# A change to a kernel

A Trainium2 kernel in Tile for eight cores. Each change is traced through the code before it is run; then its result is given, and at the end why.

## The inputs

From the reference program:

~~~python
kernel_name = 'mk_seq_postln_d1_jaxref_r4_3f31a7'
_drawn_inputs = setup_float32
def setup_float32(seed: int=0):
    np.random.seed(seed)
    _w = jnp.asarray
    def _L0_attn_setup():
        import math
        import jax, jax.numpy as jnp
        import numpy as np
        NUM_HEADS = 32
        HIDDEN = 1024
        HEAD_DIM = HIDDEN // NUM_HEADS
        NEG_INF = -1e+30
        def _alibi_slopes(n: int) -> jnp.ndarray:
            cp2 = 2 ** math.floor(math.log2(n))
            base = 2.0 ** (-2.0 ** (-(math.log2(cp2) - 3)))
            slopes = base ** np.arange(1, cp2 + 1, dtype=np.float64)
            if cp2 != n:
                extra_base = 2.0 ** (-2.0 ** (-(math.log2(2 * cp2) - 3)))
                rem = min(cp2, n - cp2)
                extra = extra_base ** np.arange(1, 1 + 2 * rem, 2, dtype=np.float64)
                slopes = np.concatenate([slopes, extra])
            return jnp.asarray(slopes, dtype=jnp.float32)
        key = jax.random.key(0)
        k1, k2, k3 = jax.random.split(key, 3)
        B, S = (2, 512)
        hidden_states = jax.random.normal(k1, (B, S, HIDDEN), dtype=jnp.float32)
        Wqkv = jax.random.normal(k2, (HIDDEN, NUM_HEADS * HEAD_DIM + 2 * HEAD_DIM), dtype=jnp.float32) * 0.02
        Wo = jax.random.normal(k3, (HIDDEN, HIDDEN), dtype=jnp.float32) * 0.02
        return {'hidden_states': hidden_states, 'Wqkv': Wqkv, 'Wo': Wo}
    _L0_attn_in = _L0_attn_setup()
    def _L0_ffn_setup():
        import jax, jax.numpy as jnp
        import numpy as np
        GROUP_SIZE = 128
        QMAX = 7.0
        QMIN = -8.0
        def quantize_dequantize(w):
            out_f, in_f = w.shape
            wg = w.reshape(out_f, in_f // GROUP_SIZE, GROUP_SIZE)
            absmax = jnp.max(jnp.abs(wg), axis=-1, keepdims=True)
            scale = absmax / QMAX
            safe_scale = jnp.where(scale > 0, scale, 1.0)
            q = jnp.clip(jnp.round(wg / safe_scale), QMIN, QMAX)
            wq = q * scale
            return wq.reshape(out_f, in_f)
        key = jax.random.key(0)
        k1, k2, k3 = jax.random.split(key, 3)
        B, S, D_IN, D_OUT = (4, 512, 1024, 1024)
        x = jax.random.normal(k1, (B, S, D_IN), dtype=jnp.float32)
        weight = jax.random.normal(k2, (D_OUT, D_IN), dtype=jnp.float32) * 0.02
        bias = jax.random.normal(k3, (D_OUT,), dtype=jnp.float32) * 0.02
        return {'x': x, 'weight': weight, 'bias': bias}
    _L0_ffn_in = _L0_ffn_setup()
    _d = {'L0_attn_hidden_states': _L0_attn_in['hidden_states'], 'L0_attn_Wqkv': _L0_attn_in['Wqkv'], 'L0_attn_Wo': _L0_attn_in['Wo'], 'L0_ffn_weight': _L0_ffn_in['weight'], 'L0_ffn_bias': _L0_ffn_in['bias']}
    _x0 = _d['L0_attn_hidden_states']
    _d['L0_attn_hidden_states'] = jax.random.normal(jax.random.fold_in(jax.random.key(0), 1), (4, 1024, 1024), dtype=_x0.dtype)
    del _x0
    return _d
def setup_float32(seed=0):
    import zlib
    import numpy as np
    out = dict(_drawn_inputs(seed))
    spreads = {}
    factors = {'L0_ffn_bias': 3.407}
    for name, (base, spread) in spreads.items():
        noise = np.random.default_rng([zlib.crc32(name.encode()), seed]).standard_normal(out[name].shape)
        drawn = base * np.exp(spread * noise) if base else spread * noise
        out[name] = jnp.asarray(drawn.astype(out[name].dtype))
    for name, factor in factors.items():
        out[name] = (out[name] * factor).astype(out[name].dtype)
    return out
def setup_inputs():
    return {k: jnp.asarray(v).astype(jnp.bfloat16) for k, v in setup_float32(0).items()}
~~~

## The kernel

This version passes the check below.

~~~python
import math
import ml_dtypes
import numpy as np
import concourse.bass as bass
from concourse import mybir
from concourse.libnrt import PhysicalAddress, get_dma_mask_from_physical, logical_to_physical_core_id
AF = mybir.ActivationFunctionType
ALU = mybir.AluOpType
AX = mybir.AxisListType
ET = mybir.EngineType
BF = mybir.dt.bfloat16
F32 = mybir.dt.float32
I32 = mybir.dt.int32
H = 1024
NHEAD = 32
D = 32
EPS = 1e-5
MAGIC = 12582912.0
NAUG = 3
def input_shard_spec():
    return {
        "L0_attn_hidden_states": (("core_a", "core_b"), None, None),
        "L0_ffn_weight": (("core_a", "core_b", "hbm"), None),
    }
def _slopes():
    base = 2.0 ** (-(2.0 ** (-(math.log2(NHEAD) - 3))))
    return base ** np.arange(1, NHEAD + 1, dtype=np.float64)
def _split(v, n):
    out, rem = [], np.asarray(v, np.float64)
    for _ in range(n):
        p = rem.astype(np.float32).astype(ml_dtypes.bfloat16)
        out.append(p)
        rem = rem - p.astype(np.float64)
    return out
def _tables():
    bf = ml_dtypes.bfloat16
    p = np.arange(128)
    i = np.arange(64)
    par_tab = np.zeros((2, 128, 256), bf)
    for par in range(2):
        own = (p[:64, None] <= i[None, :])
        oth = (p[:64, None] <= i[None, :]) if par == 1 else (p[:64, None] < i[None, :])
        m = np.concatenate([own, oth], 0).astype(np.float32)
        par_tab[par, :, 0:128] = np.concatenate([m, m], 1).astype(bf)
        kloc = np.concatenate([2 * p[:64], 2 * p[:64] + 1 - 2 * par]).astype(np.float32)
        for r in range(4):
            par_tab[par, 32 * r, 128:256] = kloc.astype(bf)
            par_tab[par, 32 * r + 1, 128:256] = kloc.astype(bf)
            par_tab[par, 32 * r + 2:32 * r + 5, 128:256] = bf(1.0)
    s = _slopes()
    t = np.arange(512)
    am = np.zeros((4, 5, NAUG, 512), bf)
    for h in range(4 * NAUG):
        g, r = divmod(h, 4)
        c = max(0.0, 127.0 * s[h] - 60.0)
        hi, lo = _split(np.full(512, s[h]), 2)
        am[r, 0, g], am[r, 1, g] = hi, lo
        shi = hi.astype(np.float64) + lo.astype(np.float64)
        v = _split(-2.0 * shi * t - c, 3)
        for k in range(3):
            am[r, 2 + k, g] = v[k]
    sel = np.zeros((8, 128, 8), np.float32)
    for r in range(8):
        sel[r, :, r] = 1.0
    eh = np.zeros((2, 128, 8, NHEAD - 4 * NAUG), np.float32)
    for par in range(2):
        kloc = np.concatenate([2 * p[:64] + par, 2 * p[:64] + 1 - par])
        k = kloc[:, None] + 128 * np.arange(8)[None, :]
        eh[par] = np.exp(s[None, None, 4 * NAUG:] * (k[:, :, None] - 512.0))
    return eh.reshape(2, 128, -1), par_tab, am.reshape(4, 5, NAUG * 512), np.eye(128, dtype=np.float32).astype(bf), sel
def kernel(tc, ins, outs):
    nc = tc.nc
    x = ins["L0_attn_hidden_states"]
    wqkv = ins["L0_attn_Wqkv"]
    wo = ins["L0_attn_Wo"]
    wf = ins["L0_ffn_weight"]
    bf_ = ins["L0_ffn_bias"]
    out = outs[0]
    eh_np, par_np, am_np, id_np, sel_np = _tables()
    par_d = nc.inline_tensor(par_np, name="partab")
    am_d = nc.inline_tensor(am_np, name="alitab")
    eh_d = nc.inline_tensor(eh_np, name="ehtab")
    id_d = nc.inline_tensor(id_np, name="identab")
    sel_d = nc.inline_tensor(sel_np, name="seltab")
    SC = D ** -0.5
    pid = nc.sync.partition_id()
    par = pid & 1
    with (
        tc.sbuf_pool(name="wts", bufs=1) as wp,
        tc.sbuf_pool(name="work", bufs=2) as wk,
        tc.psum_pool(name="ps_s", bufs=3) as pss,
        tc.psum_pool(name="ps_g", bufs=2) as psg,
    ):
        xo = [wp.tile([128, H], BF, name=f"xo{j}") for j in range(4)]
        xv = x[0].rearrange("(c two) h -> c two h", two=2)
        wkv = wp.tile([128, 8, 64], BF, name="wkv")
        wq = wp.tile([128, 8, H], BF, name="wq")
        wos = wp.tile([128, 8, H], BF, name="wos")
        ident = wp.tile([128, 128], BF, name="ident")
        ptab = wp.tile([128, 256], BF, name="ptab")
        am = wp.tile([128, NAUG, 512], BF, name="am")
        eh = wp.tile([128, 8, NHEAD - 4 * NAUG], F32, name="eh")
        vh = wp.tile([128, 8, NHEAD - 4 * NAUG, 33], BF, name="vh")
        sel = wp.tile([128, 8], F32, name="sel")
        wsh = wk.tile([128, 8, 128], BF, name="wsh", tag="rq")
        bb = wp.tile([128, H], BF, name="bb")
        wqv = wqkv[:, :].rearrange("(t p) n -> p t n", p=128)
        nc.scalar.dma_start(out=ident[:], in_=id_d[:, :])
        for j in range(4):
            nc.sync.dma_start(out=xo[j][:], in_=xv[128 * j:128 * j + 128, bass.ds(par, 1), :])
            if j == 0:
                nc.sync.dma_start(out=wkv[:], in_=wqv[:, :, H:H + 64])
        nc.sync.dma_start(out=wq[:, :, 0:256], in_=wqv[:, :, 0:256])
        nc.sync.dma_start(out=ptab[:], in_=par_d[bass.ds(par, 1), :, :])
        for r in range(4):
            nc.scalar.dma_start(out=am[32 * r:32 * r + 5, :, :], in_=am_d[r])
        nc.sync.dma_start(out=eh[:], in_=eh_d[bass.ds(par, 1), :, :])
        nc.sync.dma_start(out=sel[:], in_=sel_d[bass.ds(pid, 1), :, :])
        ones = wp.tile([128, 1], BF, name="ones")
        nc.vector.memset(ones[:], 1.0)
        dum = wp.tile([128, 1], F32, name="dum")
        nc.vector.memset(dum[:], 1.0)
        nc.scalar.activation(dum[:], dum[:], AF.Exp)
        def rsqrt(y, v):
            yi, t = y.bitcast(I32), wk.tile([128, 2], F32, name="nwt")
            nc.vector.tensor_single_scalar(yi, v.bitcast(I32), 1, op=ALU.logical_shift_right)
            nc.vector.tensor_scalar(out=yi, in0=yi, scalar1=-1.0, scalar2=float(0x5F3759DF), op0=ALU.mult, op1=ALU.add)
            for _ in range(3):
                nc.vector.scalar_tensor_tensor(out=t[:, 0:1], in0=y, scalar=v, in1=y, op0=ALU.mult, op1=ALU.mult)
                nc.vector.tensor_scalar(out=t[:, 1:2], in0=t[:, 0:1], scalar1=-0.5, scalar2=1.5, op0=ALU.mult, op1=ALU.add)
                nc.vector.tensor_tensor(out=y, in0=y, in1=t[:, 1:2], op=ALU.mult)
        vv = wp.tile([128, 8, 32], BF, name="vv")
        krv = wk.tile([128, 8, 64], BF, name="krv", tag="rT")
        wall = wp.tile([128, 8, 8, 128], BF, name="wall")
        every = [wp.tile([128, 8, H], BF, name=f"every{j}") for j in range(4)]
        fin = xo
        xT = wp.tile([128, 8, 512], BF, name="xT")
        kt = wp.tile([128, 8, 128], BF, name="kt")
        va = wp.tile([128, 8, 33], BF, name="va")
        qt = [wp.tile([128, 512], BF, name=f"qt{g}") for g in range(8)]
        NP = 3
        pt = [wp.tile([128, 4, H], BF, name=f"pt{i}") for i in range(NP)]
        for i in range(NP):
            nc.gpsimd.memset(pt[i][:, :, 0:64], 0.0)
        nc.gpsimd.memset(va[:, :, 32:33], 1.0)
        with tc.collective(replica_groups=[list(range(8))], shared_outs=[krv[:], vv[:], wall[:]] + [e[:] for e in every], sems=14) as cc, tc.manual_schedule(engines={ET.PE}):
            k_sem, w_sem, v_sem = cc.sems[0], cc.sems[1], cc.sems[6]
            wk4 = wk.tile([128, 8, 4, 32], BF, name="wk4", tag="aT")
            nc.vector.tensor_copy(wk4[:], wkv[:, :, None, 0:32].broadcast_to([128, 8, 4, 32]))
            kvp = pss.tile([128, 2, 512], F32, name="kvp", tag="s")
            vps = kvp[0:64, 1, 0:256].rearrange("p (a b) -> p a b", a=8)
            def kvproj(j):
                for t in range(8):
                    nc.tensor.matmul(kvp[:, 0, 128 * j:128 * j + 128], wk4[:, t, :, :].rearrange("p a b -> p (a b)"), xT[:, t, 128 * j:128 * j + 128], start=(j == 0 and t == 0), stop=(t == 7), skip_group_check=True)
            def vproj():
                for kb in range(8):
                    for t in range(8):
                        nc.tensor.matmul(vps[:, kb, :], xT[:, t, 64 * kb:64 * kb + 64], wkv[:, t, 32:64], start=(kb == 0 and t == 0), stop=(t == 7), skip_group_check=True)
            for j in range(4):
                tp = psg.tile([128, 8, 128], BF, name="tp", tag="gen")
                for t in range(8):
                    nc.tensor.transpose(tp[:, t, :], xo[j][:, 128 * t:128 * t + 128], ident[:])
                eng = nc.vector.tensor_copy if j % 2 == 0 else nc.scalar.copy
                eng(xT[:, :, 128 * j:128 * j + 128], tp[:])
                if j > 0:
                    kvproj(j - 1)
            kvproj(3)
            vproj()
            kto = wk.tile([128, 8, 64], BF, name="kto", tag="rT")
            nc.vector.tensor_scalar(out=kto[:], in0=kvp[:, 0, :].rearrange("p (a b) -> p a b", a=8), scalar1=SC, scalar2=None, op0=ALU.mult)
            nc.scalar.copy(vv[0:64], vps)
            nc.vector.tensor_copy(kt[:, :, 0:64], kto[:])
            for arm in tc.SwitchCoreId([ET.Pool], n=128):
                dst = PhysicalAddress.from_phys(logical_to_physical_core_id(arm.logical ^ 1))
                mask = get_dma_mask_from_physical(arm.pa.phys, dst.phys)
                n = bin(get_dma_mask_from_physical(dst.phys, arm.pa.phys)).count("1")
                cc.remote_dma(krv[:], kto[:], remote_sem=k_sem, pid=dst.pnc, routing_id=dst.rid, dma_engine_mask=mask)
                cc.remote_dma(vv[64:128], vv[0:64], remote_sem=v_sem, pid=dst.pnc, routing_id=dst.rid, dma_engine_mask=mask)
                cc.wait_inc(k_sem, n, acquire=[krv[:]])
                cc.wait_inc(v_sem, n, acquire=[vv[64:128]])
            nc.vector.tensor_copy(kt[:, :, 64:128], krv[:])
            nc.gpsimd.tensor_copy(va[:, :, 0:32], vv[:])
            for h0 in range(256, 1024, 256):
                nc.vector.tensor_copy(wq[:, 0:1, h0:h0 + 1], krv[:, 0:1, 0:1])
                nc.sync.dma_start(out=wq[:, :, h0:h0 + 256], in_=wqv[:, :, h0:h0 + 256])
            nc.vector.tensor_copy(wsh[:, 0:1, 0:1], krv[:, 0:1, 0:1])
            nc.sync.dma_start(out=wsh[:], in_=wf[:, :].rearrange("p (g i) -> p g i", g=8))
            nc.vector.tensor_copy(wos[:, 0:1, 0:1], krv[:, 0:1, 0:1])
            nc.sync.dma_start(out=wos[:], in_=wo[:, :].rearrange("(t p) n -> p t n", p=128))
            nc.sync.dma_start(out=bb[:], in_=bf_[None, :].broadcast_to([128, H]))
            def qproj(g):
                st = {}
                def piece(t):
                    if t == 0:
                        st["qp"] = psg.tile([128, 512], F32, name="qp", tag="gen")
                    nc.tensor.matmul(st["qp"][:], wq[:, t, 128 * g:128 * g + 128], xT[:, t, :], start=(t == 0), stop=(t == 7))
                    if t == 7:
                        nc.vector.tensor_copy(qt[g][:], st["qp"][:])
                return [(0.263, lambda t=t: piece(t)) for t in range(8)]
            for _, f in qproj(0) + qproj(1):
                f()
            for g in range(NAUG, 8):
                h0 = 4 * (g - NAUG)
                nc.gpsimd.tensor_tensor(out=vh[:, :, h0:h0 + 4, :], in0=va[:, :, None, :].broadcast_to([128, 8, 4, 33]), in1=eh[:, :, h0:h0 + 4, None].broadcast_to([128, 8, 4, 33]), op=ALU.mult)
            def wprep():
                amx = wk.tile([128, 8], F32, name="amx", bufs=1)
                nc.vector.tensor_reduce(out=amx[:], in_=wsh[:], axis=AX.X, op=ALU.max, apply_absolute_value=True)
                scl = wk.tile([128, 8], F32, name="scl", bufs=1)
                nc.vector.tensor_scalar(out=scl[:], in0=amx[:], scalar1=1.0 / 7.0, scalar2=None, op0=ALU.mult)
                saf = wk.tile([128, 8], F32, name="saf", bufs=1)
                nc.vector.tensor_scalar(out=saf[:], in0=scl[:], scalar1=0.0, scalar2=None, op0=ALU.is_le)
                nc.vector.tensor_tensor(out=saf[:], in0=saf[:], in1=scl[:], op=ALU.add)
                nc.vector.reciprocal(saf[:], saf[:])
                wf32 = wk.tile([128, 8, 128], F32, name="wf32", tag="u")
                nc.gpsimd.tensor_tensor(out=wf32[:], in0=wsh[:], in1=saf[:, :, None].broadcast_to([128, 8, 128]), op=ALU.mult)
                nc.vector.tensor_scalar(out=wf32[:], in0=wf32[:], scalar1=MAGIC, scalar2=MAGIC, op0=ALU.add, op1=ALU.subtract)
                nc.vector.tensor_scalar(out=wf32[:], in0=wf32[:], scalar1=7.0, scalar2=-8.0, op0=ALU.min, op1=ALU.max)
                nc.gpsimd.tensor_tensor(out=wf32[:], in0=wf32[:], in1=scl[:, :, None].broadcast_to([128, 8, 128]), op=ALU.mult)
                ws = wk.tile([128, 1], F32, name="ws", bufs=1)
                nc.vector.tensor_reduce(out=ws[:], in_=wf32[:], axis=AX.XY, op=ALU.add)
                nc.vector.tensor_scalar(out=ws[:], in0=ws[:], scalar1=-1.0 / H, scalar2=-1.0 / H, op0=ALU.mult, op1=ALU.add)
                idw = wk.tile([128, 8, 128], F32, name="idw", tag="u")
                nc.gpsimd.tensor_tensor(out=idw[:], in0=ident[:, None, :].broadcast_to([128, 8, 128]), in1=sel[:, :, None].broadcast_to([128, 8, 128]), op=ALU.mult)
                wc = wk.tile([128, 8, 128], BF, name="wc", tag="aT")
                nc.vector.scalar_tensor_tensor(out=wc[:], in0=wf32[:], scalar=ws[:, 0:1], in1=idw[:], op0=ALU.add, op1=ALU.add)
                wtp = psg.tile([128, 8, 128], BF, name="wtp", tag="gen")
                for t in range(8):
                    nc.tensor.transpose(wtp[:, t, :], wc[:, t, :], ident[:])
                wT = wk.tile([128, H], BF, name="wT", tag="rT")
                nc.vector.tensor_copy(wT[:], wtp[:].rearrange("p a b -> p (a b)"))
                inc = cc.remote_dma_broadcast_einops(wall[:].rearrange("p r i o -> p r (i o)"), wT[:], remote_sem=w_sem, repeat="R p f -> S p R f")
                cc.wait_inc(w_sem, inc, acquire=[wall[:]])
            npt = [0]
            def attention(j, g, at):
                P = pt[npt[0] % NP]
                npt[0] += 1
                blocks = [(2 * j + 1, 64, 64)] + [(kb, 0, 128) for kb in range(2 * j, -1, -1)]
                units, cur, width = [], [], 0
                for b in blocks:
                    if width + b[2] > 512:
                        units.append(cur)
                        cur, width = [], 0
                    cur.append(b)
                    width += b[2]
                units.append(cur)
                def scores(u, col):
                    n = sum(b[2] for b in u)
                    sp = [pss.tile([128, 2, 512], F32, name="sp", tag="s") for _ in range(2)]
                    o = 0
                    for bi, (kb, c0, w) in enumerate(u):
                        c = 128 * j + c0
                        for r in range(4):
                            nc.tensor.matmul(sp[r // 2][:, r % 2, o:o + w], kt[32 * r:32 * r + 32, kb, :], qt[g][32 * r:32 * r + 32, c:c + w], start=(bi == 0), stop=(g >= NAUG), skip_group_check=True)
                        if g < NAUG:
                            for r in range(4):
                                nc.tensor.matmul(sp[r // 2][:, r % 2, o:o + w], ptab[32 * r:32 * r + 5, 128:256], am[32 * r:32 * r + 5, g, c - 64 * kb:c - 64 * kb + w], start=False, stop=True, skip_group_check=True)
                        o += w
                    for a in range(2):
                        nc.scalar.activation(P[:, 2 * a:2 * a + 2, col:col + n], sp[a][:, :, 0:n], AF.Exp)
                    if col == 64:
                        nc.vector.tensor_tensor(out=P[:, :, 64:192], in0=P[:, :, 64:192], in1=ptab[:, None, 0:128].broadcast_to([128, 4, 128]), op=ALU.mult)
                nb = len(blocks)
                st = {}
                def pvs(b0, b1):
                    if b0 == 0:
                        st["pv"] = psg.tile([128, 4, 33], F32, name="pv", tag="gen")
                    pv = st["pv"]
                    for r in range(4):
                        for bi in range(b0, b1):
                            kb = blocks[bi][0]
                            mv = va[:, kb, :] if g < NAUG else vh[:, kb, 4 * (g - NAUG) + r, :]
                            nc.tensor.matmul(pv[:, r, :], P[:, r, 128 * bi:128 * bi + 128], mv, start=(r == 0 and bi == 0), stop=(bi == nb - 1), skip_group_check=True)
                    if b1 == nb:
                        rc = wk.tile([128, 4, 1], F32, name="rc", bufs=3)
                        nc.vector.reciprocal(rc[:], pv[:, :, 32:33])
                        nc.vector.tensor_tensor(out=at[:, g, :].rearrange("p (r d) -> p r d", r=4), in0=pv[:, :, 0:32], in1=rc[:].broadcast_to([128, 4, 32]), op=ALU.mult)
                steps, col, b0 = [], 64, 0
                for u in units:
                    steps.append((lambda u=u, col=col: scores(u, col), lambda b0=b0, b1=b0 + len(u): pvs(b0, b1)))
                    col += sum(b[2] for b in u)
                    b0 += len(u)
                return steps, P
            def post(j, at):
                st = {}
                def tr():
                    tp = psg.tile([128, 8, 128], BF, name="atp", tag="gen")
                    for t in range(8):
                        nc.tensor.transpose(tp[:, t, :], at[:, t, :], ident[:])
                    st["aT"] = wk.tile([128, 8, 128], BF, name="aT")
                    nc.vector.tensor_copy(st["aT"][:], tp[:])
                    st["rT"] = wk.tile([128, 8, 128], BF, name="rT")
                    st["rq"] = wk.tile([128, 8, 128], BF, name="rq")
                def wo_b(ho):
                    if ho % 4 == 0:
                        st["rp"] = psg.tile([128, 4, 128], F32, name="rp", tag="gen")
                    rp = st["rp"]
                    for t in range(8):
                        nc.tensor.matmul(rp[:, ho % 4, :], wos[:, t, 128 * ho:128 * ho + 128], st["aT"][:, t, :], start=(t == 0), stop=(t == 7), skip_group_check=True)
                    if ho % 4 == 3:
                        sl = slice(ho - 3, ho + 1)
                        nc.vector.tensor_tensor(out=st["rT"][:, sl, :], in0=rp[:], in1=xT[:, sl, 128 * j:128 * j + 128], op=ALU.add)
                        nc.gpsimd.tensor_tensor(out=st["rq"][:, sl, :], in0=st["rT"][:, sl, :], in1=st["rT"][:, sl, :], op=ALU.mult)
                def stats():
                    sp_ = psg.tile([128, 2], F32, name="stp", tag="gen")
                    for k, src in enumerate((st["rT"], st["rq"])):
                        for t in range(8):
                            nc.tensor.matmul(sp_[:, k:k + 1], src[:, t, :], ones[:], start=(k == 0 and t == 0), stop=(t == 7), skip_group_check=True)
                    mv = wk.tile([128, 2], F32, name="mv")
                    nc.vector.tensor_scalar(out=mv[:], in0=sp_[:], scalar1=1.0 / H, scalar2=None, op0=ALU.mult)
                    v = wk.tile([128, 4], F32, name="vv")
                    nc.vector.tensor_tensor(out=v[:, 0:1], in0=mv[:, 0:1], in1=mv[:, 0:1], op=ALU.mult)
                    nc.vector.scalar_tensor_tensor(out=v[:, 1:2], in0=mv[:, 1:2], scalar=EPS, in1=v[:, 0:1], op0=ALU.add, op1=ALU.subtract)
                    rstd = wk.tile([128, 1], F32, name="rstd")
                    rsqrt(rstd[:], v[:, 1:2])
                    nc.vector.tensor_tensor(out=v[:, 2:3], in0=v[:, 1:2], in1=rstd[:], op=ALU.mult)
                    nc.vector.tensor_scalar(out=v[:, 3:4], in0=v[:, 1:2], scalar1=EPS, scalar2=None, op0=ALU.mult)
                    st["v"] = v
                    st["u"] = wk.tile([128, 2, 512], F32, name="u")
                    st["bs"] = wk.tile([128, 2, 6], F32, name="bs")
                def ffn_q(q):
                    hh = q // 4
                    if q % 4 == 0:
                        st["up"] = psg.tile([128, 512], F32, name="up", tag="gen")
                    up = st["up"]
                    for t in range(2 * (q % 4), 2 * (q % 4) + 2):
                        nc.tensor.matmul(up[:], st["rT"][:, t, :], wall[:, 4 * hh:4 * hh + 4, t, :], start=(t == 0), stop=(t == 7))
                    if q % 4 == 3:
                        nc.vector.scalar_tensor_tensor(out=st["u"][:, hh, :], in0=bb[:, 512 * hh:512 * hh + 512], scalar=st["v"][:, 2:3], in1=up[:], op0=ALU.mult, op1=ALU.add)
                        nc.vector.bn_stats(st["bs"][:, hh, :], st["u"][:, hh, :])
                def ln():
                    ag = wk.tile([128, 2], F32, name="ag")
                    nc.vector.bn_aggr(ag[:], st["bs"][:].rearrange("p a b -> p (a b)"))
                    w = wk.tile([128, 3], F32, name="w3")
                    nc.vector.tensor_tensor(out=w[:, 0:1], in0=ag[:, 1:2], in1=st["v"][:, 3:4], op=ALU.add)
                    rsqrt(w[:, 1:2], w[:, 0:1])
                    nc.vector.tensor_scalar(out=fin[j][:], in0=st["u"][:].rearrange("p a b -> p (a b)"), scalar1=ag[:, 0:1], scalar2=w[:, 1:2], op0=ALU.subtract, op1=ALU.mult)
                def send():
                    sem = cc.sems[2 + j]
                    for arm in tc.SwitchCoreId([ET.Pool, ET.SP], n=128):
                        r = arm.logical % 8
                        if r != 0:
                            dst = PhysicalAddress.from_phys(logical_to_physical_core_id(arm.logical - r))
                            mask = get_dma_mask_from_physical(arm.pa.phys, dst.phys)
                            cc.remote_dma(every[j][:, r, :], fin[j][:], remote_sem=sem, pid=dst.pnc, routing_id=dst.rid, dma_engine_mask=mask)
                        else:
                            n = sum(bin(get_dma_mask_from_physical(logical_to_physical_core_id(arm.logical + s), arm.pa.phys)).count("1") for s in range(1, 8))
                            for s in range(8):
                                if s == 1:
                                    cc.wait_inc(sem, n, acquire=[every[j][:]])
                                ov = out[s // 2].rearrange("(c two) h -> c two h", two=2)
                                nc.sync.dma_start(out=ov[128 * j:128 * j + 128, s % 2, :], in_=fin[j][:] if s == 0 else every[j][:, s, :])
                return ([(0.53, tr)] + [(0.53, lambda q=q: wo_b(q)) for q in range(8)] + [(0.5, stats)]
                        + [(0.53, lambda q=q: ffn_q(q)) for q in range(8)] + [(0, ln), (0, send)])
            def post_last(at):
                j = 0
                rp = pss.tile([128, 8, 128], F32, name="rp0", tag="s")
                aT = wk.tile([128, 8, 128], BF, name="aT")
                rT = wk.tile([128, 8, 128], BF, name="rT")
                rq = wk.tile([128, 8, 128], BF, name="rq")
                def res():
                    for ho in range(8):
                        nc.tensor.matmul(rp[:, ho, :], ident[:], xT[:, ho, 0:128], start=(ho % 4 == 0), stop=False, skip_group_check=True)
                def tr(g):
                    tp = psg.tile([128, 128], BF, name="atp0", tag="gen")
                    nc.tensor.transpose(tp[:], at[:, g, :], ident[:])
                    nc.vector.tensor_copy(aT[:, g, :], tp[:])
                def wo_g(g):
                    for ho in range(8):
                        nc.tensor.matmul(rp[:, ho, :], wos[:, g, 128 * ho:128 * ho + 128], aT[:, g, :], start=False, stop=(g == 7), skip_group_check=True)
                def tail(plast):
                    nc.scalar.activation(dum[:], plast[:, 0, 64:65], AF.Sqrt)
                    nc.vector.tensor_copy(rT[:, 0:4, :], rp[:, 0:4, :])
                    nc.scalar.copy(rT[:, 4:8, :], rp[:, 4:8, :])
                    nc.vector.tensor_tensor(out=rq[:, 0:4, :], in0=rT[:, 0:4, :], in1=rT[:, 0:4, :], op=ALU.mult)
                    nc.scalar.activation(rq[:, 4:8, :], rT[:, 4:8, :], AF.Square)
                    sp_ = psg.tile([128, 2], F32, name="stp0", tag="gen")
                    ups = [pss.tile([128, 2, 512], F32, name="up0", tag="s") for _ in range(2)]
                    v = wk.tile([128, 4], F32, name="vv")
                    mv = wk.tile([128, 2], F32, name="mv")
                    u = wk.tile([128, 4, 256], F32, name="u")
                    bs = wk.tile([128, 4, 6], F32, name="bs0")
                    for q in range(4):
                        up = ups[q // 2][:, q % 2, 0:256]
                        for t in range(8):
                            nc.tensor.matmul(up, rT[:, t, :], wall[:, 2 * q:2 * q + 2, t, :], start=(t == 0), stop=(t == 7))
                        if q == 0:
                            for k, src in enumerate((rT, rq)):
                                for t in range(8):
                                    nc.tensor.matmul(sp_[:, k:k + 1], src[:, t, :], ones[:], start=(k == 0 and t == 0), stop=(t == 7), skip_group_check=True)
                            nc.vector.tensor_scalar(out=mv[:], in0=sp_[:], scalar1=1.0 / H, scalar2=None, op0=ALU.mult)
                            nc.vector.tensor_tensor(out=v[:, 0:1], in0=mv[:, 0:1], in1=mv[:, 0:1], op=ALU.mult)
                            nc.vector.scalar_tensor_tensor(out=v[:, 1:2], in0=mv[:, 1:2], scalar=EPS, in1=v[:, 0:1], op0=ALU.add, op1=ALU.subtract)
                            nc.scalar.activation(v[:, 2:3], v[:, 1:2], AF.Sqrt)
                            nc.vector.tensor_scalar(out=v[:, 3:4], in0=v[:, 1:2], scalar1=EPS, scalar2=None, op0=ALU.mult)
                        nc.vector.scalar_tensor_tensor(out=u[:, q, :], in0=bb[:, 256 * q:256 * q + 256], scalar=v[:, 2:3], in1=up, op0=ALU.mult, op1=ALU.add)
                        nc.vector.bn_stats(bs[:, q, :], u[:, q, :])
                    ag = wk.tile([128, 2], F32, name="ag")
                    nc.vector.bn_aggr(ag[:], bs[:].rearrange("p a b -> p (a b)"))
                    w = wk.tile([128, 3], F32, name="w3")
                    nc.scalar.activation(w[:, 0:1], ag[:, 1:2], AF.Sqrt, bias=v[:, 3:4])
                    nc.vector.reciprocal(w[:, 1:2], w[:, 0:1])
                    nc.vector.scalar_tensor_tensor(out=w[:, 2:3], in0=ag[:, 0:1], scalar=-1.0, in1=w[:, 1:2], op0=ALU.mult, op1=ALU.mult)
                    nc.scalar.activation(fin[0][:, 512:1024], u[:, 2:4, :].rearrange("p a b -> p (a b)"), AF.Identity, bias=w[:, 2:3], scale=w[:, 1:2])
                    nc.vector.tensor_scalar(out=fin[0][:, 0:512], in0=u[:, 0:2, :].rearrange("p a b -> p (a b)"), scalar1=ag[:, 0:1], scalar2=w[:, 1:2], op0=ALU.subtract, op1=ALU.mult)
                    for arm in tc.SwitchCoreId([ET.Pool, ET.SP], n=128):
                        r = arm.logical % 8
                        if r != 0:
                            dst = PhysicalAddress.from_phys(logical_to_physical_core_id(arm.logical - r))
                            mask = get_dma_mask_from_physical(arm.pa.phys, dst.phys)
                            cc.remote_dma(every[j][:, r, :], fin[j][:], remote_sem=cc.sems[6 + r], pid=dst.pnc, routing_id=dst.rid, dma_engine_mask=mask)
                        else:
                            for s in range(8):
                                if s:
                                    n = bin(get_dma_mask_from_physical(logical_to_physical_core_id(arm.logical + s), arm.pa.phys)).count("1")
                                    cc.wait_inc(cc.sems[6 + s], n, acquire=[every[j][:, s, :]])
                                ov = out[s // 2].rearrange("(c two) h -> c two h", two=2)
                                nc.sync.dma_start(out=ov[128 * j:128 * j + 128, s % 2, :], in_=fin[j][:] if s == 0 else every[j][:, s, :])
                return res, tr, wo_g, tail
            fill, nslot = [], [1]
            def slot():
                budget = sum(c for c, _ in fill) / max(nslot[0], 1) + 0.13
                nslot[0] -= 1
                while fill and (fill[0][0] <= budget or nslot[0] <= 0):
                    c, f = fill.pop(0)
                    budget -= c
                    f()
            late = None
            for j in (3, 2, 1, 0):
                at = wk.tile([128, 8, 128], BF, name="at")
                nu = 2 if j >= 2 else 1
                if j == 0:
                    res, tr0, wo0, tail = post_last(at)
                for g in range(8):
                    steps, P = attention(j, g, at)
                    if j == 3:
                        if g + 2 < 8:
                            fill += qproj(g + 2)
                        if g == 3:
                            fill.append((0.53, wprep))
                        nslot[0] = nu
                    for s_, pv_ in steps:
                        s_()
                        if late is not None:
                            slot()
                            late[0]()
                            if late[1] is not None:
                                fill += late[1]
                                nslot[0] = 8 * nu - 1
                        late = (pv_, None)
                    if j == 0:
                        if g == 0:
                            res()
                        if g >= 2:
                            wo0(g - 2)
                        if g >= 1:
                            tr0(g - 1)
                    if g == 7 and j:
                        late = (late[0], post(j, at))
            late[0]()
            for _, f in fill:
                f()
            wo0(6)
            tr0(7)
            wo0(7)
            tail(P)
~~~

## The check

Each version is built for the chip and then run in the instruction-level simulator with its race detector on. The run must end, and the outputs must be finite and agree with the reference within bounds. A version can fail by a data race, a semaphore race, a deadlock, NaN or inf, wrong values, a read of memory that it has not written, or a refusal by the build. The simulator fills memory that was never written with NaN and refuses most reads of bytes that still belong to an earlier tile. Tile gives a tile its slot at its first write; tiles of one tag take their slots in the order in which the code first writes them, while other ready work may be reordered; a deadlock over slots is found when the kernel is built.

## Change 1, to the kernel above

~~~diff
--- before.py
+++ after.py
@@ -122,13 +122,13 @@
         nc.vector.memset(dum[:], 1.0)
         nc.scalar.activation(dum[:], dum[:], AF.Exp)
         def rsqrt(y, v):
-            yi, t = y.bitcast(I32), wk.tile([128, 2], F32, name="nwt")
-            nc.vector.tensor_single_scalar(yi, v.bitcast(I32), 1, op=ALU.logical_shift_right)
-            nc.vector.tensor_scalar(out=yi, in0=yi, scalar1=-1.0, scalar2=float(0x5F3759DF), op0=ALU.mult, op1=ALU.add)
-            for _ in range(3):
-                nc.vector.scalar_tensor_tensor(out=t[:, 0:1], in0=y, scalar=v, in1=y, op0=ALU.mult, op1=ALU.mult)
-                nc.vector.tensor_scalar(out=t[:, 1:2], in0=t[:, 0:1], scalar1=-0.5, scalar2=1.5, op0=ALU.mult, op1=ALU.add)
-                nc.vector.tensor_tensor(out=y, in0=y, in1=t[:, 1:2], op=ALU.mult)
+            e = nc.gpsimd
+            yi, t = y.bitcast(I32), wk.tile([128, 2], F32, name="nwt", bufs=3)
+            e.tensor_scalar(out=yi, in0=v.bitcast(I32), scalar1=-0.5, scalar2=float(0x5F3759DF), op0=ALU.mult, op1=ALU.add)
+            for _ in range(2):
+                e.tensor_scalar(out=t[:, 0:1], in0=y, scalar1=y, scalar2=v, op0=ALU.mult, op1=ALU.mult)
+                e.tensor_scalar(out=t[:, 1:2], in0=t[:, 0:1], scalar1=-0.5, scalar2=1.5, op0=ALU.mult, op1=ALU.add)
+                e.tensor_tensor(out=y, in0=y, in1=t[:, 1:2], op=ALU.mult)
         vv = wp.tile([128, 8, 32], BF, name="vv")
         krv = wk.tile([128, 8, 64], BF, name="krv", tag="rT")
         wall = wp.tile([128, 8, 8, 128], BF, name="wall")
@@ -145,6 +145,11 @@
         nc.gpsimd.memset(va[:, :, 32:33], 1.0)
         with tc.collective(replica_groups=[list(range(8))], shared_outs=[krv[:], vv[:], wall[:]] + [e[:] for e in every], sems=14) as cc, tc.manual_schedule(engines={ET.PE}):
             k_sem, w_sem, v_sem = cc.sems[0], cc.sems[1], cc.sems[6]
+            wz = wk.tile([128, 512], BF, name="wz", tag="at")
+            nc.vector.memset(wz[:], 0.0)
+            wps = pss.tile([128, 512], F32, name="wps", tag="s")
+            for i in range(8):
+                nc.tensor.matmul(wps[:], wz[:, 0:128], wz[:], start=True, stop=True)
             wk4 = wk.tile([128, 8, 4, 32], BF, name="wk4", tag="aT")
             nc.vector.tensor_copy(wk4[:], wkv[:, :, None, 0:32].broadcast_to([128, 8, 4, 32]))
             kvp = pss.tile([128, 2, 512], F32, name="kvp", tag="s")
@@ -299,7 +304,8 @@
                     if ho % 4 == 3:
                         sl = slice(ho - 3, ho + 1)
                         nc.vector.tensor_tensor(out=st["rT"][:, sl, :], in0=rp[:], in1=xT[:, sl, 128 * j:128 * j + 128], op=ALU.add)
-                        nc.gpsimd.tensor_tensor(out=st["rq"][:, sl, :], in0=st["rT"][:, sl, :], in1=st["rT"][:, sl, :], op=ALU.mult)
+                        eng = nc.gpsimd if ho == 3 else nc.vector
+                        eng.tensor_tensor(out=st["rq"][:, sl, :], in0=st["rT"][:, sl, :], in1=st["rT"][:, sl, :], op=ALU.mult)
                 def stats():
                     sp_ = psg.tile([128, 2], F32, name="stp", tag="gen")
                     for k, src in enumerate((st["rT"], st["rq"])):
@@ -308,12 +314,12 @@
                     mv = wk.tile([128, 2], F32, name="mv")
                     nc.vector.tensor_scalar(out=mv[:], in0=sp_[:], scalar1=1.0 / H, scalar2=None, op0=ALU.mult)
                     v = wk.tile([128, 4], F32, name="vv")
-                    nc.vector.tensor_tensor(out=v[:, 0:1], in0=mv[:, 0:1], in1=mv[:, 0:1], op=ALU.mult)
-                    nc.vector.scalar_tensor_tensor(out=v[:, 1:2], in0=mv[:, 1:2], scalar=EPS, in1=v[:, 0:1], op0=ALU.add, op1=ALU.subtract)
+                    nc.gpsimd.tensor_tensor(out=v[:, 0:1], in0=mv[:, 0:1], in1=mv[:, 0:1], op=ALU.mult)
+                    nc.gpsimd.tensor_scalar(out=v[:, 1:2], in0=mv[:, 1:2], scalar1=EPS, scalar2=v[:, 0:1], op0=ALU.add, op1=ALU.subtract)
                     rstd = wk.tile([128, 1], F32, name="rstd")
                     rsqrt(rstd[:], v[:, 1:2])
-                    nc.vector.tensor_tensor(out=v[:, 2:3], in0=v[:, 1:2], in1=rstd[:], op=ALU.mult)
-                    nc.vector.tensor_scalar(out=v[:, 3:4], in0=v[:, 1:2], scalar1=EPS, scalar2=None, op0=ALU.mult)
+                    nc.gpsimd.tensor_tensor(out=v[:, 2:3], in0=v[:, 1:2], in1=rstd[:], op=ALU.mult)
+                    nc.gpsimd.tensor_scalar(out=v[:, 3:4], in0=v[:, 1:2], scalar1=EPS, scalar2=None, op0=ALU.mult)
                     st["v"] = v
                     st["u"] = wk.tile([128, 2, 512], F32, name="u")
                     st["bs"] = wk.tile([128, 2, 6], F32, name="bs")
@@ -331,9 +337,9 @@
                     ag = wk.tile([128, 2], F32, name="ag")
                     nc.vector.bn_aggr(ag[:], st["bs"][:].rearrange("p a b -> p (a b)"))
                     w = wk.tile([128, 3], F32, name="w3")
-                    nc.vector.tensor_tensor(out=w[:, 0:1], in0=ag[:, 1:2], in1=st["v"][:, 3:4], op=ALU.add)
+                    nc.gpsimd.tensor_tensor(out=w[:, 0:1], in0=ag[:, 1:2], in1=st["v"][:, 3:4], op=ALU.add)
                     rsqrt(w[:, 1:2], w[:, 0:1])
-                    nc.vector.tensor_scalar(out=fin[j][:], in0=st["u"][:].rearrange("p a b -> p (a b)"), scalar1=ag[:, 0:1], scalar2=w[:, 1:2], op0=ALU.subtract, op1=ALU.mult)
+                    nc.gpsimd.tensor_scalar(out=fin[j][:], in0=st["u"][:].rearrange("p a b -> p (a b)"), scalar1=ag[:, 0:1], scalar2=w[:, 1:2], op0=ALU.subtract, op1=ALU.mult)
                 def send():
                     sem = cc.sems[2 + j]
                     for arm in tc.SwitchCoreId([ET.Pool, ET.SP], n=128):
@@ -349,7 +355,7 @@
                                     cc.wait_inc(sem, n, acquire=[every[j][:]])
                                 ov = out[s // 2].rearrange("(c two) h -> c two h", two=2)
                                 nc.sync.dma_start(out=ov[128 * j:128 * j + 128, s % 2, :], in_=fin[j][:] if s == 0 else every[j][:, s, :])
-                return ([(0.53, tr)] + [(0.53, lambda q=q: wo_b(q)) for q in range(8)] + [(0.5, stats)]
+                return ([(0.53, tr), (0, None)] + [(0.53, lambda q=q: wo_b(q)) for q in range(8)] + [(0, None), (0.5, stats)]
                         + [(0.53, lambda q=q: ffn_q(q)) for q in range(8)] + [(0, ln), (0, send)])
             def post_last(at):
                 j = 0
@@ -373,14 +379,14 @@
                     nc.scalar.copy(rT[:, 4:8, :], rp[:, 4:8, :])
                     nc.vector.tensor_tensor(out=rq[:, 0:4, :], in0=rT[:, 0:4, :], in1=rT[:, 0:4, :], op=ALU.mult)
                     nc.scalar.activation(rq[:, 4:8, :], rT[:, 4:8, :], AF.Square)
-                    sp_ = psg.tile([128, 2], F32, name="stp0", tag="gen")
-                    ups = [pss.tile([128, 2, 512], F32, name="up0", tag="s") for _ in range(2)]
+                    sp_ = pss.tile([128, 2], F32, name="stp0", tag="s")
+                    ups = [psg.tile([128, 512], F32, name="up0", tag="gen") for _ in range(2)] + [pss.tile([128, 2, 512], F32, name="up1", tag="s") for _ in range(2)]
                     v = wk.tile([128, 4], F32, name="vv")
                     mv = wk.tile([128, 2], F32, name="mv")
                     u = wk.tile([128, 4, 256], F32, name="u")
                     bs = wk.tile([128, 4, 6], F32, name="bs0")
                     for q in range(4):
-                        up = ups[q // 2][:, q % 2, 0:256]
+                        up = ups[q][:, 0:256] if q < 2 else ups[q][:, 0, 0:256]
                         for t in range(8):
                             nc.tensor.matmul(up, rT[:, t, :], wall[:, 2 * q:2 * q + 2, t, :], start=(t == 0), stop=(t == 7))
                         if q == 0:
@@ -423,6 +429,10 @@
                 while fill and (fill[0][0] <= budget or nslot[0] <= 0):
                     c, f = fill.pop(0)
                     budget -= c
+                    if f is None:
+                        if nslot[0] > 0:
+                            break
+                        continue
                     f()
             late = None
             for j in (3, 2, 1, 0):
@@ -458,7 +468,8 @@
                         late = (late[0], post(j, at))
             late[0]()
             for _, f in fill:
-                f()
+                if f is not None:
+                    f()
             wo0(6)
             tr0(7)
             wo0(7)
~~~

### Trace

1. Hunks in order.
 - `rsqrt`: moves to `nc.gpsimd`; one `tensor_scalar` with factor -0.5 replaces shift plus negate; two Newton steps instead of three; `nwt` gets `bufs=3`.
 - `wz`/`wps`: a zero tile on tag "at", a PSUM tile on tag "s", eight matmuls never read.
 - `wo_b`: the second half of `rq` goes to VectorE.
 - `stats`: four small operations go to GpSimd.
 - `ln`: the variance add and the write of `fin[j]` go to GpSimd.
 - `post`: two `(0, None)` markers in the list.
 - `tail`: `stp0` moves from "gen" to "s"; `up` becomes two "gen" tiles and two "s" tiles.
 - `slot` and the last drain: handle `None`.

2. `rsqrt` arithmetic. Is the seed still right without an integer shift? For v near 1 the bits are about 1.065e9; the Trainium skill says ordinary elementwise paths compute in fp32. So -0.5 times that plus 1597463007 is rounded to 24 significant bits, an error of about 64 to 128 units of the last place of an fp32 mantissa, or 1e-5 relative. The seed itself is wrong by up to 3.4%. Newton gives about 1.7e-3, then about 5e-6. The destination `fin[j]` is bf16 with steps near 4e-3. Two trips suffice.

3. `rsqrt` operands. `e.tensor_scalar(out=t[:, 0:1], in0=y, scalar1=y, scalar2=v, ...)` forms y·y·v, the product of the old line. `y` and `v` are both fp32 [128, 1], so the two pointer scalars share a dtype. The bytes of `y` are first written through `yi`, an int32 view of the same [128, 1] region, before any read: `rstd` in `stats`, `w[:, 1:2]` in `ln`. Column `w[:, 0:1]` is written by the line before the call. No read precedes its write.

4. GpSimd operands in `stats` and `ln`. GpSimd cannot reach PSUM. The one PSUM read, `mv` from `sp_`, stays on `nc.vector`; everything moved reads `mv`, `v`, `rstd`, `t`, `ag`, `w`, `st["u"]`, all SBUF. The new `v[:, 1:2]` line computes (mv1 + EPS) - v0, matching the old `scalar_tensor_tensor`. `u` is still written by VectorE from `up`. Pool instructions that follow each other through SBUF have to be ordered; here Tile generates the semaphores.

5. Could Pool block? On core r = 0, `cc.wait_inc(sem, n, ...)` sits in an arm over Pool and SP, and now later `rsqrt` and `fin` work of core 0 queues behind it. The increment comes from the other seven cores' `remote_dma` of `fin[j]`. Those cores take the `r != 0` arm, which has no `cc.wait_inc`; their earlier `wait_inc` calls are on `krv`, `vv` and `wall`. Core 0's contribution to these is issued in the `j == 3` part, before `send` of j = 3 is traced. Nothing that the seven cores need sits behind core 0's wait, so no circle forms; core 0 only becomes later.

6. `wz` and `wps`. `wz` is 1024 bytes in a tag whose tiles are 2048 bytes; `memset` fills all of it before the matmuls. Tag "at" has 2 slots: `wz`, then `at` for j = 3, 2, 1, 0; `wz` ends with its eighth matmul. `wps` is [128, 512] fp32, one 2 KiB bank, within a two-bank slot. Each matmul has `start=True`, so it overwrites and no stale data is added. `kvp` takes the next slot, and `kvp[...]` opens with its own `start`. Operands are bf16 with K = 128, M = 128, N = 512, legal.

7. SBUF space. Pool `wts` is 185,078 bytes per partition (`every` 65,536, `pt` 24,576, three 16,384-byte tiles `wq`, `wos`, `wall`, `vh` 10,560, the rest smaller). `work` has four 2048-byte tags twice, 16,384, and `u` twice, 8,192: 209,654. Small tiles (`amx`, `scl`, `saf`, `ws`, `rc`, `mv`, `vv`, `rstd`, `bs`, `bs0`, `ag`, `w3`) add about 530, and `nwt` goes from 16 to 24. About 210,210 of about 212,800 bytes; padding about fifteen small tags to 32 bytes adds only a few hundred. The growth is 8 bytes, or one padded slot. It fits.

8. The markers. Can `f()` meet `None`? `slot` tests `if f is None` before `f()`, and the last loop has `if f is not None`. The remaining direct loop, `for _, f in qproj(0) + qproj(1)`, has no markers. With `nslot > 0` a marker ends the slot; otherwise `continue`.
 First trip of post(3): nu = 2, nslot = 15, total 17·0.53 + 0.5 = 9.51, budget about 0.76: `tr` runs, then the marker breaks. A middle slot runs one `wo_b` per trip. The fifteenth slot sees nslot 0 and drains everything, `send` included. For post(1), nslot = 7, budget about 1.49: `tr` alone first, and g = 7 drains. Piece order is unchanged, so each `st[...]` key is set before its use.

9. Slots of "gen" under the new pacing. At most one filler tile is open (`atp`, then `rp`, `rp`, `stp`, `up`, `up`), and at most one `pv`, held across a slot only when j ≥ 2. For j = 0 `atp0` opens after `pv` is read and closes at its copy. That is two of two slots; a third request waits only for a reader already traced. The tag `aT` at j = 0: post(1)'s `tr` runs in the slot of g = 1, before `tr0(0)`; two slots hold both.

10. Slots in `tail`. Does "s" need four? First writes: `up0` q = 0 (gen), `stp0` (s), `up0` q = 1 (gen), `up1` q = 2, `up1` q = 3 (s). The "s" demand is `rp0`, `stp0` and two `up1`, with three slots. `rp0` is last read by the two copies into `rT`, which the eight `up` matmuls of q = 0 already need, so its slot frees before. The "gen" demand is two, after `atp0` and `pv` are done. No circle.
 The banks: each `up` now owns a bank; `stp0` has its own slot, so its `start=(k == 0 and t == 0)` clears no other group. Column k = 1 finds its bits clear and overwrites. `up` indexing `ups[q][:, 0:256]` and `ups[q][:, 0, 0:256]` fits the two shapes, 256 columns each.

11. `rq` split: ho = 3 to GpSimd and ho = 7 to VectorE write disjoint slices `sl`; `stats` reads both through Tile's tracking. `fin[j]` is `xo[j]`, last read by the early transposes, and `send` reads it after the GpSimd write of all 1024 columns, ordered by the same tracking.

12. Weighing. No fault was found. The riskiest new access is the four-tile demand on the three slots of tag "s" in `tail`; it is closed by `nc.scalar.copy(rT[:, 4:8, :], rp[:, 4:8, :])`, which ends `rp0` before `stp0` is written. Remaining doubt lies in the GpSimd int32 `tensor_scalar`, whose rules are not printed in full. The forecast is a pass.

Verdict before the run: it passes the check (chance of passing: 87 in 100).

### Result

The version passed the check.

## Why change 1 passed

A near version deadlocked:

~~~text
concourse.bass_interp.DeadlockException: Deadlock detected!
Tile stp_2220 (needed by I-2221, InstMatmult from kernel.py::312) is waiting for a slot of tag 'gen' of pool 'ps_g' (bufs=2); all of that tag's slots are held by pv_2182, up_2154.
If the tiles on a line above must be live at the same time, raise bufs= for their tag or give some of them another tag.
Core 0, ins I-2222, InstMatmult from kernel.py::312 deadlocked waiting for instruction I-2221, InstMatmult from kernel.py::312 to start in instruction I-2222
Core 0, ins I-2223, InstMatmult from kernel.py::312 deadlocked waiting for instruction I-2222, InstMatmult from kernel.py::312 to start in instruction I-2223
[cut]
~~~

From that version to this one:

~~~diff
--- before.py
+++ after.py
@@ -305,5 +305,6 @@
                         sl = slice(ho - 3, ho + 1)
                         nc.vector.tensor_tensor(out=st["rT"][:, sl, :], in0=rp[:], in1=xT[:, sl, 128 * j:128 * j + 128], op=ALU.add)
-                        nc.gpsimd.tensor_tensor(out=st["rq"][:, sl, :], in0=st["rT"][:, sl, :], in1=st["rT"][:, sl, :], op=ALU.mult)
+                        eng = nc.gpsimd if ho == 3 else nc.vector
+                        eng.tensor_tensor(out=st["rq"][:, sl, :], in0=st["rT"][:, sl, :], in1=st["rT"][:, sl, :], op=ALU.mult)
                 def stats():
                     sp_ = psg.tile([128, 2], F32, name="stp", tag="gen")
@@ -355,6 +356,6 @@
                                 ov = out[s // 2].rearrange("(c two) h -> c two h", two=2)
                                 nc.sync.dma_start(out=ov[128 * j:128 * j + 128, s % 2, :], in_=fin[j][:] if s == 0 else every[j][:, s, :])
-                return ([(0.53, tr)] + [(0.53, lambda q=q: wo_b(q)) for q in range(8)] + [(0.53, lambda q=q: ffn_q(q)) for q in range(2)] + [(0.5, stats)]
-                        + [(0.53, lambda q=q: ffn_q(q)) for q in range(2, 8)] + [(0, ln), (0, send)])
+                return ([(0.53, tr), (0, None)] + [(0.53, lambda q=q: wo_b(q)) for q in range(8)] + [(0, None), (0.5, stats)]
+                        + [(0.53, lambda q=q: ffn_q(q)) for q in range(8)] + [(0, ln), (0, send)])
             def post_last(at):
                 j = 0
@@ -429,4 +430,8 @@
                     c, f = fill.pop(0)
                     budget -= c
+                    if f is None:
+                        if nslot[0] > 0:
+                            break
+                        continue
                     f()
             late = None
@@ -464,5 +469,6 @@
             late[0]()
             for _, f in fill:
-                f()
+                if f is not None:
+                    f()
             wo0(6)
             tr0(7)
~~~

The easiest place to break is pool `ps_g`, tag "gen", with two slots. While `post(3)` runs inside j = 2, each attention group has two units, so `pv` is opened by the first `pvs` and stays open across a `slot()` call until the second. That leaves one slot for filler tiles.

The list `(0, None), (0.5, stats)` followed by `ffn_q(q)` for all eight q keeps one filler tile open at a time: `atp`, `rp`, `rp`, `stp`, `up`, `up`, each finished before the next is first written.

The near version put `ffn_q(0)` and `ffn_q(1)` before `stats`. `up`, opened at `q % 4 == 0`, is closed only at `q % 4 == 3`, so it was still open when `stats` asked for `stp`. The message says this: `stp_2220` waits while the slots are held by `pv_2182, up_2154`. PE order is the written order under `tc.manual_schedule(engines={ET.PE})`, so the matmuls that would finish either tile stand behind the waiting one.

The deciding rule, two slots with three live tiles, comes from the code and the message. The parent kernel had the same safe piece order. The build found that deadlock, so no program reached a chip.

The trace in hindsight. The forecast was right. Step 9 decided it: one filler tile plus one `pv`, two of two slots, with step 8 confirming unchanged piece order. Its riskiest access in step 12, tag "s" in `tail`, is closed soundly, but the near run shows "gen" in `post` as the place that breaks.

Step 5 is false: "later `rsqrt` and `fin` work of core 0 queues behind it". `cc.wait_inc` is called without `block_collective=True`, so it executes nothing and holds no engine; core 0's later accesses of `every[j]` wait for the count. Step 5 also puts all of core 0's contributions "in the `j == 3` part": its sends of `kto` and `vv` are issued before the j loop, and only the broadcast of `wT` falls in j = 3. The absence of a circle still stands.

Recounted and correct: 185,078 and 210,210 bytes, 9.51 total, budgets 0.76 and 1.49. The result settles step 12's doubt about the int32 `tensor_scalar` on GpSimd for the build and simulator only; chip not run.

To carry over. When a change reorders filler pieces around a tile held across slots, list which tiles of the tag stay open between pieces and compare that count with `bufs`. Under `tc.manual_schedule(engines={ET.PE})`, a piece that opens a tile must reach its closing piece before another piece asks for the same tag if all of the tag's slots are then held and the matmuls that would finish any of these tiles stand behind the waiting one.
